# A change to a kernel

A Trainium2 kernel in raw Bass. Each change is traced through the code before it is run; then its result is given, and at the end why.

## The inputs

The reference program's inputs, by name, type and shape:

~~~text
L0_attn_x: float32 [2, 1024, 128]
L0_attn_W_qkv_v: float32 [32, 128]
L0_attn_W_qkv_u: float32 [384, 32]
L0_attn_W_o_v: float32 [32, 128]
L0_attn_W_o_u: float32 [128, 32]
L0_ffn_gate_w: float32 [128, 32]
L0_ffn_shared_gate_w: float32 [128, 256]
L0_ffn_shared_up_w: float32 [128, 256]
L0_ffn_shared_down_w: float32 [256, 128]
L0_ffn_routed_gate_w: float32 [32, 128, 256]
L0_ffn_routed_up_w: float32 [32, 128, 256]
L0_ffn_routed_down_w: float32 [32, 256, 128]
~~~

## The kernel

This version passes the check below. Parts that the changes do not touch are left out, as marked.

~~~python
from contextlib import ExitStack
import concourse.bass as bass
from concourse import mybir
F32 = mybir.dt.float32
BF16 = mybir.dt.bfloat16
I32 = mybir.dt.int32
U32 = mybir.dt.uint32
ALU = mybir.AluOpType
ACT = mybir.ActivationFunctionType
AX_X = mybir.AxisListType.X
P = 128
BANK = 512
TILES = 16
QUADS = TILES // 4
TOKENS = TILES * P
EXPERTS = 32
INNER = 256
WROW = 3 * INNER
PAGE = P // 2
TURNS = EXPERTS
SLOTS = 2 * TURNS * PAGE
assert (TOKENS - 1) // PAGE <= TURNS
ROW = P + 4
BLANKS = 4
# ... lines 25 to 30 stand in the diff
HEADS = 16
HD = 8
SEQ = 1024
GH = 4
GROUPS = 2 * HEADS // GH
UNITS = 2 * GROUPS
CHUNKS = SEQ // P
QW = 512
PARTS = 2
WEIGHED = QW // PARTS
STEPS = CHUNKS * GH
AHEAD = 8
MBLOCKS = GH * QW // P
# ... lines 44 to 55 left out
TILES_OF = ((0, TILES), (0, FIRST_TILES), (FIRST_TILES, TILES))
# ... lines 57 to 69 left out
    users, core, late = [(("m", 0), SCORE_BANKS[0])], 1, 0
# ... lines 71 to 98 left out
def ring_signals(n, j, r):
    tiles_per_ffn = len(range(r % 4, TURNS, 4))
    return 16 * n * tiles_per_ffn + 4 * (j - r % 4)
def at_least(eng, sem, value):
    if not isinstance(value, int) or value > 0:
        eng.wait_ge(sem, value)
def build(nc, x_in, w_qkv_v, w_qkv_ut, w_o_v, w_o_ut, gate_w, sh_gate, sh_up, sh_down, r_gate, r_up, r_down, out):
    def quad_rows(rows, g):
        part = rows[g // 2 * BATCH_TILES * P:(g // 2 + 1) * BATCH_TILES * P, :].rearrange("(p t) h -> p t h", t=BATCH_TILES)
        return part[:, 4 * (g % 2):4 * (g % 2) + 4, :]
    x_rows = x_in.rearrange("b s h -> (b s) h")
    out_rows = out.rearrange("b s h -> (b s) h")
    with ExitStack() as ctx:
# ... lines 112 to 116 left out
        y_dram = [nc.dram_tensor(f"y{n}", (TOKENS, P), F32, kind="Internal").ap() for n in range(2)]
        q_dram = nc.dram_tensor("q_parts", (3, P, 2 * SEQ), BF16, kind="Internal").ap()
        k_dram = nc.dram_tensor("k_parts", (3, 2 * P, SEQ), BF16, kind="Internal").ap()
        pair = [ctx.enter_context(nc.psum_tensor(f"pair{i}", [P, 2 * BANK], F32)) for i in range(2)]
        bank = [pair[i // 2][:, i % 2 * BANK:(i % 2 + 1) * BANK] for i in range(4)]
        bank += [ctx.enter_context(nc.psum_tensor(f"bank{i}", [P, BANK], F32))[:, :] for i in range(4, 8)]
        w_exp = sb("w_exp", [P, EXPERTS * WROW])
        w_sh = sb("w_sh", [P, WROW])
        gate_sb = sb("gate_sb", [P, EXPERTS])
        wv_sb = sb("wv_sb", [32, P])
        wut_sb = sb("wut_sb", [32, 3 * P])
        wov_sb = sb("wov_sb", [32, P])
        wout_sb = sb("wout_sb", [32, P])
        w_qkv = sb("w_qkv", [P, 3 * P])
        w_out = sb("w_out", [P, P])
# ... lines 132 to 138 stand in the diff
        onesb = sb("onesb", [P, P], BF16)
        iota_i = sb("iota_i", [P, EXPERTS], I32)
        rev = sb("rev", [P, EXPERTS])
        slot_tile_i = sb("slot_tile_i", [P, 1], I32)
        slot_tile = sb("slot_tile", [P, 1])
        zeros = sb("zeros", [P, EXPERTS + 1])
        empty_row = sb("empty_row", [P, ROW])
        stats = sb("stats", [P, TILES, 6])
        mv = sb("mv", [P, TILES, 2])
        var = sb("var", [P, TILES])
        seed = sb("seed", [P, TILES], I32)
        rstd = sb("rstd", [P, TILES])
        newton = sb("newton", [P, TILES])
# ... lines 152 to 176 left out
        arena = sb("arena", [P, 8 * BANK])
        silu_sb = [arena[:, i * BANK:(i + 1) * BANK] for i in range(2)]
        h_sh = [[arena[:, (2 + 2 * i + c) * BANK:(3 + 2 * i + c) * BANK] for c in range(2)] for i in range(2)]
        h_sb = [arena[:, 6 * BANK + i * INNER:6 * BANK + (i + 1) * INNER] for i in range(2)]
        hT_sb = [arena[:, 7 * BANK + i * INNER:7 * BANK + (i + 1) * INNER] for i in range(2)]
        part_sb = [arena[:, i * 768:(i + 1) * 768].bitcast(BF16).rearrange("p (c t) -> p c t", c=3) for i in range(4)]
        rest_sb = [arena[:, (6 + i) * BANK:(7 + i) * BANK] for i in range(2)]
        prob = [arena[:, i * BANK:(i + 1) * BANK] for i in range(8)]
        arena2 = sb("arena2", [P, 2, CHUNKS, GH, 32])
        flat2 = arena2[:, :, :, :, :].rearrange("p a c h d -> p (a c h d)")
        by_tile = lambda a: a.rearrange("p (t e) -> p t e", e=EXPERTS)
        v_grp = [arena2[:, i] for i in range(2)]
        v_all = sb("v_all", [P, GROUPS, CHUNKS * GH * (HD + 1)])
        v_all5 = v_all[:, :, :].rearrange("p g (c h d) -> p g c h d", c=CHUNKS, h=GH)
# ... lines 191 to 196 stand in the diff
        place = [by_tile(flat2[:, 1024:1536]), by_tile(late[1][:, 0:512])]
        onehot = [flat2[:, 1536:1792].bitcast(BF16), late[1][:, 512:768].bitcast(BF16)]
        rowmax = [sb(f"rowmax{i}", [P, MBLOCKS]) for i in range(2)]
        mrest = sb("mrest", [P, MBLOCKS])
        mpart = sb("mpart", [P, P], BF16)
        mT = sb("mT", [3 * MBLOCKS, P], BF16)
        oT = sb("oT", [P, QW])
        rden = sb("rden", [P, 4, GH])
        x_loaded = [sem(f"x_loaded{g}") for g in range(QUADS)]
        small_loaded = sem("small_loaded")
        experts_loaded = sem("experts_loaded")
        consts_ready = sem("consts_ready")
# ... lines 209 to 230 left out
        shg_ps = sem("shg_ps")
        shsilu_sb = sem("shsilu_sb")
        shh_sb = sem("shh_sb")
        shy_ps = sem("shy_ps")
        shy_added = sem("shy_added")
# ... lines 236 to 244 left out
        y_done = sem("y_done")
# ... lines 246 to 248 left out
        y_loaded = [sem(f"y_loaded{g}") for g in range(QUADS)]
# ... lines 250 to 267 left out
        score_ps = sem("score_ps")
        prob_ready = sem("prob_ready")
        pv_done = sem("pv_done")
        oT_ready = sem("oT_ready")
        o_ps = sem("o_ps")
        o_normed = sem("o_normed")
        yT_ps = sem("yT_ps")
        yT_ready = sem("yT_ready")
        proj_ps = sem("proj_ps")
        proj_added = sem("proj_added")
        stored = sem("stored")
        xn_tile = lambda t: xn[:, t, 0:P]
# ... lines 280 to 286 stand in the diff
        counts_at = (bank[4][:, 0:EXPERTS], bank[0][:, FIRST_TILES * EXPERTS:(FIRST_TILES + 1) * EXPERTS],
                     bank[3][:, 4 * EXPERTS:5 * EXPERTS])
        ring_bank = lambda kind, i: bank[BANK_OF[kind, i]]
        m_of_heads = lambda a: a.rearrange("p (a j) -> p a j", a=2)
        mpart_of = lambda c: mpart[:, 0:3 * MBLOCKS].rearrange("p (a c j) -> p a c j", a=2, c=3)[:, :, c, :]
        v_bank = lambda i: bank[(2, 3, 6, 7)[i]]
        values_src = lambda i: v_bank(i).rearrange("p (c g h d) -> p g c h d", c=4, g=HEADS // GH, h=GH)
        values_dst = lambda i, g: v_all5[:, i // 2 * GH + g, 4 * (i % 2):4 * (i % 2) + 4, :, 0:HD]
        block = ctx.enter_context(nc.Block())
        @block.sync
        def _(sp):
            for g in range(QUADS):
                sp.dma_start(xres[:, quad(g), :], quad_rows(x_rows, g)).then_inc(x_loaded[g], 16)
            for dst, src in ((gate_sb[:, :], gate_w), (w_sh[:, 0:INNER], sh_gate), (w_sh[:, INNER:2 * INNER], sh_up),
                             (w_sh[:, 2 * INNER:].rearrange("p (c h) -> p c h", c=2), sh_down.rearrange("(c p) h -> p c h", p=P)),
                             (wv_sb[:, :], w_qkv_v), (wut_sb[:, :], w_qkv_ut), (wov_sb[:, :], w_o_v), (wout_sb[:, :], w_o_ut)):
                sp.dma_start(dst, src).then_inc(small_loaded, 16)
            sp.wait_ge(consts_ready, 1)
            sp.dma_start(rows_dram[0].rearrange("(p j k) r -> p j (k r)", p=P, k=BLANKS),
# ... lines 306 to 308 left out
            for e in range(0, EXPERTS, step):
                sp.dma_start(w3[:, e:e + step, 0:INNER], r_gate[e:e + step].rearrange("e h i -> h e i")).then_inc(experts_loaded, 16)
                sp.dma_start(w3[:, e:e + step, INNER:2 * INNER], r_up[e:e + step].rearrange("e h i -> h e i")).then_inc(experts_loaded, 16)
                sp.dma_start(w3[:, e:e + step, 2 * INNER:],
                             r_down[e:e + step].rearrange("e (p c) h -> p e (c h)", c=2)).then_inc(experts_loaded, 16)
            def ffn(n):
                sp.wait_ge(scattered, 16 * TILES * (n + 1))
                def clear(j):
                    sp.dma_start(rows_dram[1][bass.ds(j * P, P), :], empty_row[:, :]).then_inc(prefilled[1], 16)
                def load(j, r):
                    at_least(sp, xeT_ps, n * TURNS + j - 3)
                    at_least(sp, ids_done, n * TURNS + j - 3)
                    sp.dma_start(xe[r][:, :], rows_dram[n].rearrange("(s q) r -> s q r", s=2)[:, bass.ds(j * PAGE, PAGE), :]).then_inc(xe_loaded[r], 16)
                for r in range(4):
                    load(r, r)
                if n == 0:
                    for r in range(4):
                        clear(r)
                with sp.Fori(1, TURNS // 4) as k:
                    for r in range(4):
                        load(4 * k + r, r)
                        if n == 0:
                            clear(4 * k + r)
# ... lines 332 to 338 stand in the diff
                    sp.wait_ge(part2_sb, i + 1)
                    if i // 2 % 2:
                        sp.dma_start(k_dram[:, b * P:(b + 1) * P, half * QW:(half + 1) * QW].rearrange("c p t -> p c t"),
                                     part_sb[i % 4]).then_inc(parts_stored[i % 4], 16)
                    else:
                        for c in range(3):
                            dst = q_dram[c, b * HALF:(b + 1) * HALF, half * 2 * QW:(half + 1) * 2 * QW]
                            sp.dma_start(dst.rearrange("r (h t) -> r h t", t=QW), part_sb[i % 4][:, c, :])\
                                .then_inc(parts_stored[i % 4], 16)
                def load_stacks(g):
                    r = g % STACKS
                    for a in range(2):
                        row = HALF * a
                        for part, n in enumerate(Q_OF_K):
# ... lines 353 to 355 left out
                            k = k_dram[part, (2 * g + a) * 2 * HD:(2 * g + a + 1) * 2 * HD, :].rearrange("(d l) t -> d (l t)", l=2)
                            sp.dma_start(q_stack[r][rows, :, :, :].rearrange("p a l t -> p (a l t)"), q).then_inc(stack_loaded[r], 16)
                            sp.dma_start(k_stack[r][rows, :, :].rearrange("p l t -> p (l t)"),
                                         k.unsqueeze(0).broadcast_to([n, HD, 2 * SEQ])).then_inc(stack_loaded[r], 16)
                def load_m(u):
                    r, half = GROUP_OF[u] % STACKS, HALF_OF[u]
                    sp.wait_ge(mT_ready, u + 1)
                    for a in range(2):
                        row = HALF * a + QK_ROWS
                        dst = q_stack[r][row:row + M_ROWS, half, :, :].rearrange("o l t -> o (l t)")
                        src = mT[a * 3 * MBLOCKS // 2:(a + 1) * 3 * MBLOCKS // 2, :]
                        sp.dma_start(dst, src).then_inc(m_loaded[u % 2], 16)
                for i in range(4):
                    store_parts(i)
                sp.wait_ge(stacks_cleared, 1)
                for i in range(4):
                    sp.wait_ge(parts_stored[i], 16 * part_stores(i))
# ... lines 373 to 379 left out
                for i in range(4):
                    sp.wait_ge(parts_stored[i], 32 * part_stores(i))
                for u in range(1, UNITS):
                    load_m(u)
                    done = (u - 1) // 2
                    if u % 2 and 1 <= done <= STACKS:
                        sp.wait_ge(pv_done, CHUNKS * 2 * done)
# ... lines 387 to 390 left out
            for g in range(QUADS):
                sp.wait_ge(out_ready, g + 1)
                sp.dma_start(quad_rows(out_rows, g), xres[:, quad(g), :]).then_inc(stored, 16)
            sp.wait_ge(stored, 16 * QUADS)
        @block.gpsimd
        def _(pool):
# ... lines 397 to 429 left out
            def ffn(n):
                pool.wait_ge(prefilled[n], 16 * (1, TURNS)[n])
# ... lines 432 to 437 left out
                def store(j, r):
                    pool.wait_ge(y_done, n * TURNS + j + 1)
                    pool.sem_inc(stores_begun, 1)
                    nc.gpsimd.indirect_dma_start(
                        y_dram[n], bass.IndirectOffsetOnAxis(slot_token[:, r:r + 1].bitcast(U32), 0),
                        yb[r % 4][:, :], None, bounds_check=TOKENS - 1, oob_is_err=False).then_inc(y_stored[r % 4], 16)
                with pool.Fori(0, TURNS // 8) as k:
                    for r in range(8):
                        store(8 * k + r, r)
            def attention():
# ... lines 448 to 455 left out
                def m_parts(u):
                    pool.wait_ge(smax_read, MBLOCKS * (u + 1))
                    at_least(pool, mT_ps, u)
# ... lines 459 to 496 left out
        def _(act):
            def xnT_out(use, g, b):
                act.wait_ge(xnT_ps, use * QUADS + g + 1)
                nc.scalar.activation(xnT[:, g * BANK:(g + 1) * BANK], b, ACT.Copy).then_inc(xnT_ready, 1)
            def transposed(use, first=0, last=QUADS):
                act.wait_ge(rstd_ready, (1, 2 + first // 2, 4)[use])
                for g in range(first, last + 1):
                    if g < last:
                        t = 4 * g + 3
                        nc.scalar.activation(xn_tile(t), xres[:, t, :], ACT.Identity, scale=rstd[:, t:t + 1],
                                             bias=shift[:, t:t + 1]).then_inc(xn_act_ready, 1)
                    if g > first:
                        xnT_out(use, g - 1, bank[(g - 1) % 2])
            def score_exp(k):
# ... lines 511 to 532 stand in the diff
                    at_least(act, gu_ps, base + j - 1)
                    nc.scalar.activation(xeT[r % 2][:, :], bank[5 + r % 2][:, 0:P], ACT.Copy).then_inc(xeT_sb, 1)
                def silu(j, r):
                    act.wait_ge(gu_ps, base + j + 1)
                    at_least(act, h_done, base + j - 1)
                    nc.scalar.activation(silu_sb[r % 2][:, 0:INNER], bank[r % 2][:, 0:INNER], ACT.Silu).then_inc(silu_done, 1)
                def y_out(j, r):
# ... lines 540 to 546 stand in the diff
                        x_out(j + 1, r + 1)
                    silu(j, r)
                    if not isinstance(j, int) or j >= 3:
                        y_out(j - 3, r + 5)
                for j in range(8):
                    turn(j, j)
                with act.Fori(1, TURNS // 8 - 1) as k:
                    for r in range(8):
                        turn(8 * k + r, r)
                for j in range(TURNS - 8, TURNS):
# ... lines 557 to 562 stand in the diff
                    nc.scalar.activation(w_qkv[:, part * P:(part + 1) * P].rearrange("p (g d l) -> p g l d", g=HEADS // 2, l=2),
# ... lines 564 to 569 stand in the diff
                    if i >= 4:
                        act.wait_ge(parts_stored[i % 4], 16 * part_stores(i))
                        act.wait_ge(part2_sb, i - 1)
                        nc.scalar.activation(rest_sb[i % 2], bank[4 + i % 4][:, :], ACT.Copy)
                    nc.scalar.activation(part_sb[i % 4][:, 0, :], bank[4 + i % 4][:, :], ACT.Copy).then_inc(part0_sb, 1)
                def part1(i):
                    if i < 4:
                        act.wait_ge(rest_ready, i + 1)
                    else:
                        act.wait_ge(rest_pool_ready, i - 3)
                    nc.scalar.activation(part_sb[i % 4][:, 1, :], rest_sb[i % 2], ACT.Copy).then_inc(part1_sb, 1)
                part0(0)
                for i in range(1, 4):
# ... lines 583 to 598 left out
                def m_out(u):
                    act.wait_ge(mT_ps, u + 1)
                    at_least(act, m_loaded[(u - 1) % 2], 32 * ((u + 1) // 2))
                    nc.scalar.activation(mT[:, :], ring_bank("m", u)[0:3 * MBLOCKS, 0:P // 2].bitcast(BF16), ACT.Copy).then_inc(mT_ready, 1)
                def yT_out(g):
                    act.wait_ge(yT_ps, g + 1)
                    nc.scalar.activation(xnT[:, g * BANK:(g + 1) * BANK], bank[1], ACT.Copy).then_inc(yT_ready, 1)
                def unit(u):
                    turns_left = UNITS - u
                    for c in range(CHUNKS):
                        for k in range(GH):
                            i = c * GH + k
                            act.wait_ge(score_ps, STEPS * u + i + 1)
                            at_least(act, pv_done, CHUNKS * u + c - 1)
# ... lines 613 to 620 left out
                def sums_out(u):
                    act.wait_ge(pv_done, CHUNKS * (u + 1))
                    at_least(act, o_ps, u)
# ... lines 624 to 631 left out
                nc.scalar.activation(escore[:, FIRST_TILES:TILES], top[:, FIRST_TILES:TILES], ACT.Silu)
# ... lines 633 to 637 left out
        def _(dve):
# ... lines 639 to 641 left out
            def add_projection(g):
                rows = xres[:, quad(g), :]
# ... lines 644 to 646 left out
            def statistics(first, last):
                for t in range(4 * first, 4 * last):
                    ins = nc.vector.bn_stats(stats[:, t, :], xres[:, t, :])
                after(ins)
                for t in range(4 * first, 4 * last):
                    ins = nc.vector.bn_aggr(mv[:, t, :], stats[:, t, :])
                after(ins)
            def inverse_std(first, last):
                tiles = slice(4 * first, 4 * last)
                v, r, h = var[:, tiles], rstd[:, tiles], newton[:, tiles]
                after(nc.vector.tensor_scalar(v, mv[:, tiles, 1], EPS, None, ALU.add))
                after(nc.vector.tensor_scalar(seed[:, tiles], v.bitcast(I32), 1, None, ALU.logical_shift_right))
                after(nc.vector.tensor_scalar(r.bitcast(I32), seed[:, tiles], -1.0, float(RSQRT_SEED), ALU.mult, ALU.add))
                for _ in range(NEWTON_STEPS):
                    after(nc.vector.scalar_tensor_tensor(out=h, in0=r, scalar=-0.5, in1=r, op0=ALU.mult, op1=ALU.mult))
                    after(nc.vector.tensor_tensor(h, h, v, ALU.mult))
                    after(nc.vector.scalar_tensor_tensor(out=r, in0=h, scalar=1.5, in1=r, op0=ALU.add, op1=ALU.mult))
            def rows(g, n):
                for t in range(4 * g, 4 * g + n):
                    ins = nc.vector.tensor_scalar(xn_tile(t), xres[:, t, :], mv[:, t, 0:1], rstd[:, t:t + 1],
                                                  ALU.subtract, ALU.mult)
                ins.then_inc(xn_ready, 1)
            def normalize(use, first=0, last=QUADS):
                if use:
# ... lines 671 to 677 stand in the diff
                    if use == 3:
                        return
                    after(ins)
                    statistics(first, last)
                else:
                    for g in range(QUADS):
                        dve.wait_ge(x_loaded[g], 16)
                        statistics(g, g + 1)
                inverse_std(first, last)
                tiles = slice(4 * first, 4 * last)
                nc.vector.scalar_tensor_tensor(out=shift[:, tiles], in0=mv[:, tiles, 0], scalar=-1.0, in1=rstd[:, tiles],
                                               op0=ALU.mult, op1=ALU.mult).then_inc(rstd_ready, 1)
                for g in range(first, last):
                    rows(g, 3)
            def sh_product(n, i):
                dve.wait_ge(shsilu_sb, 8 * n + i + 1)
                at_least(dve, shy_ps, 4 * n + i // 2 - 1)
# ... lines 695 to 701 stand in the diff
                first, last = TILES_OF[k]
                n, tiles, count = min(k, 1), slice(first, last), last - first
                logits = by_tile(bank[2])[:, tiles]
                wide = lambda a: a[:, tiles].unsqueeze(2).broadcast_to([P, count, EXPERTS])
                rev3 = rev[:, :].unsqueeze(1).broadcast_to([P, count, EXPERTS])
                if k == 1:
                    dve.wait_ge(pv_done, CHUNKS * (UNITS - 2))
                dve.wait_ge(logits_ready, k + 1)
                nc.vector.tensor_reduce(top[:, tiles], logits, AX_X, ALU.max).then_inc(top_ready, 1)
                dve.wait_ge(top_ready, k + 1)
                after(nc.vector.tensor_tensor(hit[n][:, tiles], logits, wide(top), ALU.is_equal))
                after(nc.vector.tensor_tensor(cand[n][:, tiles], hit[n][:, tiles], rev3, ALU.mult))
# ... lines 714 to 720 left out
            def weigh_rows(k):
                first, last = TILES_OF[k]
                x = xn[:, first:last, 0:P]
                after(nc.vector.tensor_tensor(x, x, score[:, first:last].unsqueeze(2).broadcast_to([P, last - first, P]), ALU.mult))
                after(nc.vector.tensor_scalar(first_slot[:, first:last], rtop[:, first:last], float(-PAGE), float(SLOTS),
# ... lines 726 to 740 left out
            def place_quad(k, g):
                n, q = min(k, 1), quad(g)
                first, _ = TILES_OF[k]
                wide = lambda a: a[:, :].unsqueeze(1).broadcast_to([P, 4, EXPERTS])
                ranks = by_tile(ranks_at[k])[:, 4 * g - first:4 * g - first + 4]
# ... lines 746 to 767 left out
            def ffn(n):
                dve.wait_ge(consts_ready, 2)
                if n == 0:
# ... lines 771 to 773 left out
                    sh_product(0, 0)
                    weigh_rows(0)
                    spare_pages(0)
                    for g in range(QUADS):
                        place_quad(0, g)
                        if g < 3:
                            sh_product(0, g + 1)
                else:
                    last = QUADS - 1
                    sh_product(1, 0)
# ... lines 784 to 786 left out
                    sh_product(1, 1)
                    inverse_std(last, QUADS)
                    tiles = quad(last)
                    nc.vector.scalar_tensor_tensor(out=shift[:, tiles], in0=mv[:, tiles, 0], scalar=-1.0, in1=rstd[:, tiles],
                                                   op0=ALU.mult, op1=ALU.mult).then_inc(rstd_ready, 1)
                    rows(last, 3)
                    sh_product(1, 2)
                    sh_product(1, 3)
                    choose(2)
                    chances(2)
                    weigh_rows(2)
                    more_pages()
# ... lines 799 to 813 stand in the diff
                    at_least(dve, y_ps, base + j - 1)
                    nc.vector.tensor_copy(hT_sb[r % 2], bank[2 + r % 2][:, 0:INNER]).then_inc(hT_done, 1)
                def product(j, r):
                    dve.wait_ge(silu_done, base + j + 1)
                    at_least(dve, hT_ps, base + j - 1)
                    by_pair = lambda a: a.rearrange("p (i c) -> p i c", c=2)
                    nc.vector.tensor_tensor(h_sb[r % 2].rearrange("p (c i) -> p i c", c=2), by_pair(bank[r % 2][:, INNER:2 * INNER]),
                                            by_pair(silu_sb[r % 2][:, 0:INNER]), ALU.mult).then_inc(h_done, 1)
                def ids(j, r):
                    dve.wait_ge(xe_loaded[r % 4], ring_signals(n, j, r) + 16)
                    at_least(dve, y_stored[r % 4], ring_signals(n, j, r) - 16)
                    nc.vector.tensor_copy(slot_token[:, r % 8:r % 8 + 1], xe[r % 4][:, P:P + 1].bitcast(I32)).then_inc(ids_done, 1)
                def turn(j, r):
                    product(j, r)
                    if not isinstance(j, int) or j >= 2:
                        hT_out(j - 2, r)
                    if not isinstance(j, int) or j + 1 < TURNS:
                        ids(j + 1, r + 1)
                ids(0, 0)
                for j in range(8):
                    turn(j, j)
                with dve.Fori(1, TURNS // 8 - 1) as k:
                    for r in range(8):
                        turn(8 * k + r, r)
                for j in range(TURNS - 8, TURNS):
# ... lines 839 to 846 stand in the diff
                    nc.vector.tensor_tensor(rest_sb[i % 2], bank[4 + i % 4][:, :], part_sb[i % 4][:, 0, :],
                                            ALU.subtract).then_inc(rest_ready, 1)
                dve.wait_ge(stacks_cleared, 1)
                for i in range(2):
                    dve.wait_ge(v_ps, i + 1)
                    src = values_src(i)
                    for g in range(HEADS // GH):
                        ins = nc.vector.tensor_copy(values_dst(i, g), src[:, g])
                    ins.then_inc(v_sb, 1)
                normalize(1, 2, 4)
                def row_max(j):
                    u, (h, t) = j // MBLOCKS, max_block(j % MBLOCKS)
                    dve.wait_ge(smax_ps, j + 1)
                    at_least(dve, mparts_ready, u - 1)
# ... lines 861 to 886 left out
                def yT_out(g):
                    dve.wait_ge(yT_ps, g + 1)
                    nc.vector.tensor_copy(xnT[:, g * BANK:(g + 1) * BANK], bank[1]).then_inc(yT_ready, 1)
                def xnT_out(g):
                    dve.wait_ge(xnT_ps, 2 * QUADS + g + 1)
                    nc.vector.tensor_copy(xnT[:, g * BANK:(g + 1) * BANK], bank[1]).then_inc(xnT_ready, 1)
# ... lines 893 to 921 left out
        def _(pe):
            pe.wait_ge(consts_ready, 2)
            def transpose_rows(use, g, b):
                pe.wait_ge(xn_ready, use * QUADS + g + 1)
                if use < 2:
                    pe.wait_ge(xn_act_ready, use * QUADS + g + 1)
# ... lines 928 to 932 left out
            def logits(n, g):
# ... lines 934 to 936 left out
                for t in range(4 * g, 4 * g + 4):
                    ins = nc.tensor.matmul(bank[2][:, t * EXPERTS:(t + 1) * EXPERTS], xnT[:, t * P:(t + 1) * P], gate_sb[:, :],
# ... lines 939 to 941 left out
            def ranks(k):
                first, last = TILES_OF[k]
                hot, own = onehot[min(k, 1)], ranks_at[k]
                here = hot[:, first * EXPERTS:last * EXPERTS]
# ... lines 946 to 953 left out
                blocks = last - first + (k == 2)
# ... lines 955 to 964 left out
            def out_transpose(g):
                pe.wait_ge(o_normed, UNITS_BEFORE[g])
                pe.wait_ge(smax_read, UNITS * MBLOCKS)
                at_least(pe, yT_ready, g)
                if g == QUADS - 1:
                    pe.wait_ge(xnT_ready, 2 * QUADS + g)
                for t in range(4):
                    ins = nc.tensor.transpose(bank[1][:, t * P:(t + 1) * P], xn_tile(4 * g + t), identf[:, :])
                ins.then_inc(yT_ps, 1)
            def project_out(g):
                pe.wait_ge(yT_ready, g + 1)
                at_least(pe, proj_added, g)
                if g == QUADS - 1:
                    pe.wait_ge(slots_ready, 2 * QUADS - 1)
                for t in range(4):
# ... lines 980 to 1004 stand in the diff
                if n == 0:
                    for g in range(QUADS):
                        at_least(pe, xnT_ready, g - 1)
                        transpose_rows(0, g, bank[g % 2])
# ... lines 1009 to 1047 stand in the diff
                    at_least(pe, xeT_sb, base + j - 1)
                    nc.tensor.transpose(bank[5 + r % 2][:, 0:P], xe[r % 4][:, 0:P], identf[:, :]).then_inc(xeT_ps, 1)
                def weights_of(j, count):
                    _, starts = nc.values_load_multi_w_load_instructions(
                        woff[0:1, bass.ds(j, count)], engines=(mybir.EngineType.PE,), min_val=0, max_val=(EXPERTS - 1) * WROW,
                        skip_runtime_bounds_check_because="VectorE takes the minimum of the expert's number and the last one's")
                    return starts
                def gate_up(j, r, e):
                    pe.wait_ge(xeT_sb, base + j + 1)
                    at_least(pe, h_done, base + j - 1)
                    nc.tensor.matmul(bank[r % 2][0:PAGE, :], xeT[r % 2][:, 0:PAGE], w_exp[:, bass.ds(e, 2 * INNER)],
                                     start=True, stop=True)
                    nc.tensor.matmul(bank[r % 2][PAGE:P, :], xeT[r % 2][:, PAGE:P], w_exp[:, j * WROW:j * WROW + 2 * INNER],
                                     start=True, stop=True).then_inc(gu_ps, 1)
                def h_transpose(j, r):
                    pe.wait_ge(h_done, base + j + 1)
                    at_least(pe, hT_done, base + j - 1)
                    for c in range(2):
                        ins = nc.tensor.transpose(bank[2 + r % 2][:, c * P:(c + 1) * P], h_sb[r % 2][:, c * P:(c + 1) * P], identf[:, :])
                    ins.then_inc(hT_ps, 1)
                def down(j, r, e):
                    pe.wait_ge(hT_done, base + j + 1)
                    at_least(pe, y_done, base + j - 1)
                    for c in range(2):
                        at = 2 * INNER + c * P
                        nc.tensor.matmul(bank[(4, 7)[r % 2]][0:PAGE, 0:P], hT_sb[r % 2][:, c * P:c * P + PAGE],
                                         w_exp[:, bass.ds(e + at, P)], start=(c == 0), stop=(c == 1))
                        ins = nc.tensor.matmul(bank[(4, 7)[r % 2]][PAGE:P, 0:P], hT_sb[r % 2][:, c * P + PAGE:(c + 1) * P],
                                               w_exp[:, j * WROW + at:j * WROW + at + P], start=(c == 0), stop=(c == 1))
# ... lines 1077 to 1083 stand in the diff
                    if j + 2 < TURNS:
                        x_transpose(j + 2, j + 2)
                    if j >= 3:
                        down(j - 3, j - 3, e_down)
                    gate_up(j + 1, j + 1, e_next)
                e = weights_of(0, 8)
                x_transpose(0, 0)
                x_transpose(1, 1)
                gate_up(0, 0, e[0])
                for j in range(7):
                    turn(j, e[j - 3] if j >= 3 else None, e[j + 1])
                for first in range(8, TURNS, 8):
                    e = weights_of(first - 4, 12)
                    for i in range(8):
                        turn(first + i - 1, e[i], e[i + 4])
                for j in range(TURNS - 4, TURNS):
# ... lines 1100 to 1109 stand in the diff
                        transpose_rows(1, g, bank[g % 2])
                def project_qk(i):
                    b, qk, half = i // 4, i // 2 % 2, i % 2
                    pe.wait_ge(xnT_ready, QUADS + 2 * b + half + 1)
                    at_least(pe, rest_ready, i - 3)
                    nc.tensor.matmul(bank[4 + i % 4][:, :], w_qkv[:, qk * P:(qk + 1) * P],
                                     xnT[:, (2 * b + half) * BANK:(2 * b + half + 1) * BANK], start=True, stop=True).then_inc(qk_ps, 1)
                def project_v(i):
                    for c in range(4):
                        t = 4 * i + c
# ... lines 1120 to 1129 stand in the diff
                for i in range(4, 8):
                    project_qk(i)
                pe.wait_ge(v_sb, 2)
                def bank_free(kind, i):
                    if USER_BEFORE[kind, i] is None:
                        if kind == "o":
                            pe.wait_ge(proj_added, QUADS - 1)
                        elif BANK_OF[kind, i] in (M_LATE, LATE_BANKS[3]):
                            pe.wait_ge(smax_read, UNITS * MBLOCKS)
                        return
                    kind, i = USER_BEFORE[kind, i]
                    if kind == "score":
                        pe.wait_ge(prob_ready, i + 1)
# ... lines 1143 to 1146 left out
                def max_scores(j, part):
# ... lines 1148 to 1150 left out
                    if part == 0:
                        if j % MBLOCKS == 0 and half == 0:
                            pe.wait_ge(stack_loaded[r], 16 * 12 * (g // STACKS + 1))
                        at_least(pe, smax_read, j - 1)
                    ins = nc.tensor.matmul(pair[j % 2][:, part * BANK:(part + 1) * BANK], q_stack[r][rows, half, l, t * P:(t + 1) * P],
                                           k_stack[r][rows, l, part * BANK:(part + 1) * BANK], start=True, stop=True)
                    if part == 1:
                        ins.then_inc(smax_ps, 1)
                def scores(u, c, k):
# ... lines 1160 to 1164 left out
                    nc.tensor.matmul(ring_bank("score", i), k_stack[r][rows, l, c * P:(c + 1) * P],
                                     q_stack[r][rows, half, l, :], start=True, stop=True).then_inc(score_ps, 1)
                def weigh(u, c, w):
                    cols = slice(w * WEIGHED, (w + 1) * WEIGHED)
                    if w == 0:
                        pe.wait_ge(prob_ready, STEPS * u + GH * (c + 1))
                        if c == 0:
                            at_least(pe, oT_ready, u)
# ... lines 1173 to 1188 left out
                def next_norm(g):
                    at_least(pe, yT_ready, QUADS - 1)
                    at_least(pe, xnT_ready, 2 * QUADS + g)
# ... lines 1192 to 1199 left out
                def unit(u):
                    pe.wait_ge(vgrp_ready, u + 1)
                    pe.wait_ge(m_loaded[u % 2], 32 * (u // 2 + 1))
                    for c in range(CHUNKS):
                        blocks = blocks_beside(u, c)
                        weighed = (u, c - 1) if c else (u - 1, CHUNKS - 1)
                        for w in range(PARTS):
                            for part in range(2):
                                for j in blocks[w:w + 1]:
                                    max_scores(j, part)
                                scores(u, c, 2 * w + part)
# ... lines 1211 to 1221 left out
                for j in range(MBLOCKS):
                    for part in range(2):
                        max_scores(j, part)
# ... lines 1225 to 1228 left out
                for j in range(MBLOCKS, MBLOCKS + AHEAD):
                    for part in range(2):
                        max_scores(j, part)
# ... lines 1232 to 1241 left out
_ORDER = ["x", "w_qkv_v", "w_qkv_ut", "w_o_v", "w_o_ut", "gate_w", "sh_gate", "sh_up", "sh_down", "r_gate", "r_up", "r_down"]
# ... lines 1243 to 1260 left out
~~~

## The check

Each version is built for the chip and then run in the instruction-level simulator with its race detector on. The run must end, and the outputs must be finite and agree with the reference within bounds. A version can fail by a data race, a semaphore race, a deadlock, NaN or inf, wrong values, a read of memory that it has not written, or a refusal by the build. The simulator fills memory that was never written with NaN and refuses most reads of bytes that still belong to an earlier tile.

## Change 1, to the kernel above

~~~diff
--- before.py
+++ after.py
@@ -25,6 +25,7 @@
 BATCH_TILES = TILES // 2
 NOWHERE = 4 * TOKENS
 EPS = 1e-5
+SH_AHEAD = (2, 3)
 RSQRT_SEED = 0x5F3759DF
 TWO_BF16_ONES = 0x3F803F80
 NEWTON_STEPS = 3
@@ -132,7 +133,6 @@
         xres = sb("xres", [P, TILES, P])
         xn = sb("xn", [P, TILES, ROW])
         xnT = sb("xnT", [P, TOKENS])
-        y_back = xnT[:, :].rearrange("p (t h) -> p t h", h=P)
         identf = sb("identf", [P, P])
         identb = sb("identb", [P, P], BF16)
         before = sb("before", [P, P], BF16)
@@ -191,6 +191,8 @@
         q_stack = [sb(f"q_stack{i}", [P, 2, 2, QW], BF16) for i in range(STACKS)]
         k_stack = [sb(f"k_stack{i}", [P, 2, SEQ], BF16) for i in range(STACKS)]
         blank_rows = q_stack[2][:, :, :, :].rearrange("p a l t -> p (a l t)").bitcast(F32)[:, 0:BLANKS * ROW]
+        y_part = lambda i: q_stack[i][:, :, :, :].rearrange("p a l t -> p (a l t)").bitcast(F32)
+        y_back = [y_part(3 * (g // 2))[:, g % 2 * BANK:(g % 2 + 1) * BANK].rearrange("p (t h) -> p t h", h=P) for g in range(QUADS)]
         late = [q_stack[i][:, :, :, :].rearrange("p a l t -> p (a l t)").bitcast(F32) for i in range(2)]
         hit = [by_tile(flat2[:, 0:512]), by_tile(late[0][:, 0:512])]
         cand = [by_tile(flat2[:, 512:1024]), by_tile(late[0][:, 512:1024])]
@@ -280,7 +282,7 @@
         quad = lambda g: slice(4 * g, 4 * g + 4)
         part_stores = lambda i: 1 if i // 2 % 2 else 3
         sh_bank = lambda n, c, part: bank[(((0, 1), (5, 6)), ((5, 7), (6, 4)))[n][c][part]]
-        shy_bank = (bank[7], bank[0])
+        shy_bank = lambda n, q: (bank[7], bank[0])[n] if q < SH_AHEAD[n] else bank[q]
         eid_row_at = (bank[4][0:1, P:2 * P], bank[3][0:1, 2 * P:3 * P])
         ranks_bank = (bank[3], bank[0], bank[3])
         ranks_at = [ranks_bank[k][:, 0:EXPERTS * (last - first)] for k, (first, last) in enumerate(TILES_OF)]
@@ -332,7 +334,7 @@
                 for i in range(4):
                     sp.wait_ge(y_stored[i], ring_signals(n + 1, i, i))
                 for g in range(QUADS):
-                    sp.dma_start(y_back[:, quad(g), :], quad_rows(y_dram[n], g)).then_inc(y_loaded[g], 16)
+                    sp.dma_start(y_back[g], quad_rows(y_dram[n], g)).then_inc(y_loaded[g], 16)
             def attention():
                 def store_parts(i):
                     b, half = i // 4, i % 2
@@ -511,22 +513,25 @@
                 first, last = TILES_OF[k]
                 act.wait_ge(top_ready, k + 1)
                 nc.scalar.activation(escore[:, first:last], top[:, first:last], ACT.Exp, scale=-1.0).then_inc(escore_ready, 1)
+            def sh_silu(n, i):
+                act.wait_ge(shg_ps, 8 * n + i + 1)
+                at_least(act, shh_sb, 8 * n + i - 1)
+                nc.scalar.activation(silu_sb[i % 2], sh_bank(n, i % 2, 0), ACT.Silu).then_inc(shsilu_sb, 1)
+            def sh_late(n):
+                for i in range(2 * SH_AHEAD[n], 2 * QUADS):
+                    sh_silu(n, i)
             def ffn(n):
-                def sh_silu(i):
-                    act.wait_ge(shg_ps, 8 * n + i + 1)
-                    at_least(act, shh_sb, 8 * n + i - 1)
-                    nc.scalar.activation(silu_sb[i % 2], sh_bank(n, i % 2, 0), ACT.Silu).then_inc(shsilu_sb, 1)
                 if n == 0:
                     transposed(0)
                     score_exp(0)
                 else:
                     for i in range(3):
-                        sh_silu(i)
+                        sh_silu(1, i)
                     transposed(2, QUADS - 1)
-                    sh_silu(3)
+                    sh_silu(1, 3)
                     score_exp(2)
-                for i in range(4 * n, 2 * QUADS):
-                    sh_silu(i)
+                for i in range(4 * n, 2 * SH_AHEAD[n]):
+                    sh_silu(n, i)
                 base = n * TURNS
                 def x_out(j, r):
                     act.wait_ge(xeT_ps, base + j + 1)
@@ -540,7 +545,7 @@
                     act.wait_ge(y_ps, base + j + 1)
                     at_least(act, y_stored[r % 4], ring_signals(n, j, r))
                     nc.scalar.activation(yb[r % 4][:, :], bank[(4, 7)[r % 2]][:, 0:P], ACT.Copy).then_inc(y_done, 1)
-                act.wait_ge(shh_sb, 8 * (n + 1))
+                act.wait_ge(shh_sb, 8 * n + 2 * SH_AHEAD[n])
                 x_out(0, 0)
                 def turn(j, r):
                     if not isinstance(j, int) or j + 1 < TURNS:
@@ -557,6 +562,8 @@
                     turn(j, j)
                 for j in range(TURNS - 3, TURNS):
                     y_out(j, j)
+                if n:
+                    sh_late(1)
             def attention():
                 act.wait_ge(weights_ps, 1)
                 for part in range(2):
@@ -564,6 +571,7 @@
                                          bank[7][:, part * P:(part + 1) * P].rearrange("p (g l d) -> p g l d", l=2, d=HD), ACT.Copy)
                 nc.scalar.activation(w_qkv[:, 2 * P:3 * P], bank[7][:, 2 * P:3 * P], ACT.Copy)
                 nc.scalar.activation(w_out[:, :], bank[7][:, 3 * P:4 * P], ACT.Copy).then_inc(weights_sb, 1)
+                sh_late(0)
                 transposed(1, 0, 2)
                 def part0(i):
                     act.wait_ge(qk_ps, i + 1)
@@ -671,7 +679,8 @@
                     for g in range(first, last):
                         x = xres[:, quad(g), :]
                         dve.wait_ge(y_loaded[g], 16 * ((use + 1) // 2))
-                        ins = nc.vector.scalar_tensor_tensor(out=x, in0=y_back[:, quad(g), :], scalar=0.5, in1=x,
+                        dve.wait_ge(shy_added, 2 * (use - 1) + g + 1)
+                        ins = nc.vector.scalar_tensor_tensor(out=x, in0=y_back[g], scalar=0.5, in1=x,
                                                              op0=ALU.mult, op1=ALU.add)
                         if use == 3:
                             ins.then_inc(out_ready, 1)
@@ -695,7 +704,7 @@
                 nc.vector.tensor_tensor(h_sh[i // 2 % 2][i % 2], sh_bank(n, i % 2, 1), silu_sb[i % 2], ALU.mult).then_inc(shh_sb, 1)
             def sh_add(n, q):
                 dve.wait_ge(shy_ps, 4 * n + q + 1)
-                nc.vector.scalar_tensor_tensor(out=xres[:, quad(q), :], in0=shy_bank[n].rearrange("p (t h) -> p t h", h=P),
+                nc.vector.scalar_tensor_tensor(out=xres[:, quad(q), :], in0=shy_bank(n, q).rearrange("p (t h) -> p t h", h=P),
                                                scalar=0.5, in1=xres[:, quad(q), :], op0=ALU.mult, op1=ALU.add)\
                     .then_inc(shy_added, 1)
             def choose(k):
@@ -799,15 +808,15 @@
                     place_quad(2, last)
                 page_owners(n)
                 sh_add(n, 0)
-                sh_product(n, 4)
+                if n:
+                    sh_product(n, 4)
                 dve.wait_ge(eid_row, n + 1)
                 nc.vector.tensor_copy(woff[:, :], eid_row_at[n]).then_inc(woff_ready, 1)
-                sh_product(n, 5)
+                if n:
+                    sh_product(n, 5)
                 sh_add(n, 1)
-                sh_product(n, 6)
-                sh_product(n, 7)
-                sh_add(n, 2)
-                sh_add(n, 3)
+                if n:
+                    sh_add(n, 2)
                 base = n * TURNS
                 def hT_out(j, r):
                     dve.wait_ge(hT_ps, base + j + 1)
@@ -839,8 +848,16 @@
                     turn(j, j)
                 for j in range(TURNS - 2, TURNS):
                     hT_out(j, j)
+                if n:
+                    sh_product(1, 6)
+                    sh_product(1, 7)
+                    sh_add(1, 3)
             def attention():
+                for i in range(2 * SH_AHEAD[0], 2 * QUADS):
+                    sh_product(0, i)
                 normalize(1, 0, 2)
+                sh_add(0, 2)
+                sh_add(0, 3)
                 for i in range(4):
                     dve.wait_ge(part0_sb, i + 1)
                     at_least(dve, part2_sb, i - 1)
@@ -980,25 +997,32 @@
                     at = (4 * g + t) * P
                     ins = nc.tensor.matmul(bank[0][:, t * P:(t + 1) * P], xnT[:, at:at + P], w_out[:, :], start=True, stop=True)
                 ins.then_inc(proj_ps, 1)
+            def sh_up(n, i, parts=(0, 1)):
+                q, c = i // 2, i % 2
+                for part in parts:
+                    if part == 0:
+                        at_least(pe, shh_sb, 8 * n + i - 1)
+                    ins = nc.tensor.matmul(sh_bank(n, c, part), w_sh[:, part * INNER + c * P:part * INNER + (c + 1) * P],
+                                           xnT[:, q * BANK:(q + 1) * BANK], start=True, stop=True)
+                    if part == 1:
+                        ins.then_inc(shg_ps, 1)
+            def sh_down(n, q, first=0, last=4):
+                pe.wait_ge(shh_sb, 8 * n + 2 * q + 2)
+                if q < SH_AHEAD[n]:
+                    at_least(pe, shy_added, 4 * n + q)
+                for t in range(first, last):
+                    for c in range(2):
+                        ins = nc.tensor.matmul(shy_bank(n, q)[:, t * P:(t + 1) * P], h_sh[q % 2][c][:, t * P:(t + 1) * P],
+                                               w_sh[:, 2 * INNER + c * P:2 * INNER + (c + 1) * P], start=(c == 0), stop=(c == 1))
+                if last == 4:
+                    ins.then_inc(shy_ps, 1)
+            def sh_late(n):
+                pe.wait_ge(y_done, TURNS * (n + 1))
+                for i in range(2 * SH_AHEAD[n], 2 * QUADS):
+                    sh_up(n, i)
+                for q in range(SH_AHEAD[n], QUADS):
+                    sh_down(n, q)
             def ffn(n):
-                def sh_up(i, parts=(0, 1)):
-                    q, c = i // 2, i % 2
-                    for part in parts:
-                        if part == 0:
-                            at_least(pe, shh_sb, 8 * n + i - 1)
-                        ins = nc.tensor.matmul(sh_bank(n, c, part), w_sh[:, part * INNER + c * P:part * INNER + (c + 1) * P],
-                                               xnT[:, q * BANK:(q + 1) * BANK], start=True, stop=True)
-                        if part == 1:
-                            ins.then_inc(shg_ps, 1)
-                def sh_down(q, first=0, last=4):
-                    pe.wait_ge(shh_sb, 8 * n + 2 * q + 2)
-                    at_least(pe, shy_added, 4 * n + q)
-                    for t in range(first, last):
-                        for c in range(2):
-                            ins = nc.tensor.matmul(shy_bank[n][:, t * P:(t + 1) * P], h_sh[q % 2][c][:, t * P:(t + 1) * P],
-                                                   w_sh[:, 2 * INNER + c * P:2 * INNER + (c + 1) * P], start=(c == 0), stop=(c == 1))
-                    if last == 4:
-                        ins.then_inc(shy_ps, 1)
                 def page_owners():
                     pe.wait_ge(eid_ready, n + 1)
                     nc.tensor.matmul(eid_row_at[n], eid[:, :], identf[:, :], start=True, stop=True).then_inc(eid_row, 1)
@@ -1009,39 +1033,35 @@
                         if g:
                             logits(0, g - 1)
                     logits(0, QUADS - 1)
-                    sh_up(0)
+                    sh_up(n, 0)
                     ranks(0)
-                    sh_up(1)
-                    sh_up(2)
-                    sh_up(3)
-                    sh_down(0)
+                    sh_up(n, 1)
+                    sh_up(n, 2)
+                    sh_up(n, 3)
+                    sh_down(n, 0)
                     page_owners()
-                    sh_up(4)
-                    sh_up(5)
                 else:
                     last = QUADS - 1
-                    sh_up(0, (0,))
+                    sh_up(n, 0, (0,))
                     out_transpose(last)
-                    sh_up(0, (1,))
+                    sh_up(n, 0, (1,))
                     project_out(last)
-                    sh_up(1)
-                    sh_up(2)
+                    sh_up(n, 1)
+                    sh_up(n, 2)
                     ranks_behind()
-                    sh_up(3)
+                    sh_up(n, 3)
                     transpose_rows(2, last, bank[1])
                     pe.wait_ge(proj_added, QUADS)
-                    sh_down(0, 0, 2)
+                    sh_down(n, 0, 0, 2)
                     logits(1, last)
-                    sh_down(0, 2, 4)
+                    sh_down(n, 0, 2, 4)
                     ranks(2)
-                    sh_up(4)
-                    sh_up(5)
+                    sh_up(n, 4)
+                    sh_up(n, 5)
                     page_owners()
-                sh_down(1)
-                sh_up(6)
-                sh_up(7)
-                sh_down(2)
-                sh_down(3)
+                sh_down(n, 1)
+                if n:
+                    sh_down(n, 2)
                 base = n * TURNS
                 def x_transpose(j, r):
                     pe.wait_ge(xe_loaded[r % 4], ring_signals(n, j, r) + 16)
@@ -1077,7 +1097,7 @@
                     ins.then_inc(y_ps, 1)
                 pe.wait_ge(woff_ready, n + 1)
                 pe.wait_ge(experts_loaded, 16 * 12)
-                pe.wait_ge(shy_added, 4 * (n + 1))
+                pe.wait_ge(shy_added, 4 * n + SH_AHEAD[n])
                 def turn(j, e_down, e_next):
                     if j >= 2:
                         h_transpose(j - 2, j - 2)
@@ -1100,10 +1120,13 @@
                     if j + 1 < TURNS:
                         h_transpose(j + 1, j + 1)
                     down(j, j, e[j - TURNS + 12])
+                if n:
+                    sh_late(1)
             def attention():
                 pe.wait_ge(y_done, TURNS)
                 nc.tensor.matmul(bank[7][:, 0:3 * P], wv_sb[:, :], wut_sb[:, :], start=True, stop=True)
                 nc.tensor.matmul(bank[7][:, 3 * P:4 * P], wov_sb[:, :], wout_sb[:, :], start=True, stop=True).then_inc(weights_ps, 1)
+                sh_late(0)
                 def sequence_rows(b):
                     for g in (2 * b, 2 * b + 1):
                         at_least(pe, xnT_ready, QUADS + g - 1)
@@ -1120,10 +1143,12 @@
                         ins = nc.tensor.matmul(v_bank(i)[:, c * P:(c + 1) * P], xnT[:, t * P:(t + 1) * P],
                                                w_qkv[:, 2 * P:3 * P], start=True, stop=True)
                     ins.then_inc(v_ps, 1)
+                pe.wait_ge(shh_sb, 2 * QUADS)
                 sequence_rows(0)
                 pe.wait_ge(weights_sb, 1)
                 for i in range(4):
                     project_qk(i)
+                pe.wait_ge(shy_added, QUADS)
                 project_v(0)
                 project_v(1)
                 sequence_rows(1)
~~~

### Trace

1. The diff, hunk by hunk.
 - `SH_AHEAD = (2, 3)` is a new constant.
 - `y_back` leaves `xnT`. It becomes four views, two in `q_stack[0]` and two in `q_stack[3]`.
 - `shy_bank(n, q)`: n=0 gives bank 7 for q 0,1 and banks 2,3 for q 2,3. n=1 gives bank 0 for q 0..2 and bank 3 for q 3.
 - SP loads `y_back[g]`.
 - ACT: `sh_silu(n, i)` is hoisted and `sh_late` is added. The wait becomes `8 * n + 2 * SH_AHEAD[n]`. The late calls stand at the end of `ffn(1)` and after `weights_sb` in `attention`.
 - DVE: `normalize` waits on `shy_added`. Products 4..7 and adds 2,3 of n=0 move into `attention`. Products 6,7 and add 3 of n=1 move behind the turns.
 - PE: `sh_up` and `sh_down` are hoisted and `sh_late` is added, the `shy_added` wait before the turns is lowered, and waits on `shh_sb` and `shy_added` are added in `attention`.

2. Do the new views fit? `q_stack[i]` holds 2*2*512 bf16, or 1024 fp32 per partition. g=0,1 take columns 0:512 and 512:1024 of stack 0, and g=2,3 the same of stack 3. 512 splits into 4 tiles of 128, the shape of `quad_rows`. Stack 3 must exist, and `STACKS` is left out. `1 <= done <= STACKS` reloads once per finished group; 8 groups give `GROUPS - STACKS == STACKS`, so 4. No tensor is added.

3. Early part, n=0. PE issues ups 0..3, down 0, owners, down 1. Up 3 needs `shh_sb` 2. Down 1 needs `shh_sb` 4 and `shy_added` 1. DVE runs products 0..3, add 0 (`shy_ps` 1), `woff`, add 1 (`shy_ps` 2). ACT runs silu 0..3, then waits for `shh_sb` 4. PE waits for `shy_added` 2. Nothing here awaits a moved product.
 Banks 0,1,5,6 were read by silu and products 0..3, which precede add 1 on DVE and are signalled. Bank 7 was read by adds 0,1. The first `gate_up`, `x_transpose` and `down` may therefore write. ACT's routed silu into `silu_sb[0]` is covered by `shh_sb` 4.

4. Late part, n=0. PE waits `y_done` 32, writes the weights into bank 7, then runs up 4 (`shh_sb` 3), up 5 (4), up 6 (5), up 7 (6), down 2 (6), down 3 (8).
 ACT: `weights_sb`, then silu 4..7, where silu 6 needs `shh_sb` 5. DVE: product 4 needs `shsilu_sb` 5 and `shy_ps` 1; product 6 needs `shsilu_sb` 7 and `shy_ps` 2. The chain advances 4, 5, 6, 7 with no cycle.
 Are banks 0,1,5,6 free? `y_done` 32 stands behind `y_ps`, `hT_done` and `h_done` 32, so every routed read is over. Down 2 into bank 2 and down 3 into bank 3 follow `hT_done` 32, already awaited by `down(31)`.
 `silu_sb[0]` was last read by routed product 30, and the same chain orders ACT behind it.

5. Does `xnT` still hold the normalized tokens at ups 4..7? These read columns 1024:2048. Formerly the y load overwrote them; now it goes to the stacks. The next printed writer is ACT's `xnT_out(1, ...)`, behind `xnT_ps`, which PE signals after `sh_late`. The same holds for quad 3 in n=1.

6. Arena overlap in attention. `part_sb[0..3]` spans columns 0:3072, which is exactly `silu_sb` plus `h_sh`. `part0(0)` waits `qk_ps` 1. PE issues that matmul after down 3 and after `pe.wait_ge(shh_sb, 2 * QUADS)`. The Trainium skill says MATMULs start and complete in program order, so the `h_sh` reads are over; `shh_sb` 8 covers DVE's silu reads. No writer gets in early.

7. PSUM in attention. `sequence_rows(0)` writes banks 0,1 after `shh_sb` 8, which covers the last ACT and DVE reads. `project_qk` uses banks 4..7; bank 7 waits for `weights_sb`. `project_v` writes banks 2,3, which adds 2,3 read; `pe.wait_ge(shy_added, QUADS)` stands before it. Does that wait form a cycle? DVE reaches adds 2,3 after `normalize(1, 0, 2)`, which needs `y_loaded[0..1]` and `shy_added` 1,2. SP's loads need only `y_stored`. There is no cycle.

8. `normalize` counts. use=1: 2*0+g+1 is 1,2 for the first call and 3,4 for the second, which follows adds 2,3. use=3: 5..8, and total adds are 8. `y_loaded` reaches 16 then 32 as before. The `shy_added` wait also covers DVE's in-place read after write on `xres`, which the Trainium skill says needs a semaphore.

9. n=1 early. Up 4 needs `shh_sb` 11, up 5 needs 12. Down 1 needs 12 and `shy_added` 5; down 2 needs 14 and `shy_added` 6. DVE: add 0, product 4 (`shy_ps` 5), `woff`, product 5, add 1 (6), add 2 (7). ACT gives silu 4,5. `eid_row` precedes down 1 on PE and needs nothing later. PE starts the turns at `shy_added` 7, so bank 0 is free.

10. n=1 late. Up 6 writes banks 5,7 and up 7 banks 6,4, after `y_done` 64. Product 6 needs `shy_ps` 6, which covers down 1's reads of `h_sh[1]`. Down 3 writes bank 3 at `shh_sb` 16. Add 3 waits `shy_ps` 8. All three engines have matching tails.

11. The new residents of `q_stack`. For n=1, stack 0 held `hit[1]` and `cand[1]`, consumed by routing before the last quad's scatters, and stack 3's attention reads precede ffn(1). For n=0, `load_stacks(0)` overwrites `y_back[0..1]`. It follows `parts_stored`, behind `part2_sb`, behind `qk_ps`, behind `xn_ready` of `normalize(1, 0, 2)`, so it is ordered.
 `load_stacks(3)` against `y_back[2..3]`, read in `normalize(1, 2, 4)`, is harder. If it stands before `store_parts(4)`, nothing printed orders it. Lines 373 to 379 are left out. If it stands behind `store_parts(4..7)`, `part2_sb` 5 closes it. Placing the late half in the last stack fits that order.

12. Could Pool's work behind `stacks_cleared` write `q_stack[0]` or `[3]` while y sits there? Lines 448 to 455 are left out. DVE and SP wait on it for `v_all` and the stacks. The printed q loads cover the QK rows and `load_m` the M rows, so q rows need no clearing if the hidden `rows` stop there. This stays open.

13. Weighing. Every printed count, bank and arena overlap closes, and no deadlock appears. The riskiest new access is the y load into `q_stack[3]`; the line that would close it is `sp.wait_ge(part2_sb, i + 1)` in `store_parts(4)`, if it comes first. Should the version fail, a data race on a stack is the likely form. The forecast is a pass.

Verdict before the run: it passes the check (chance of passing: 66 in 100).

### Result

The version passed the check. It also gave the right result on a Trainium2 chip.

## Why change 1 passed

A near version failed with a data race:

~~~text
PsumBankConflict: PSUM bank conflict (core 0): PE WRITE(pair1) and the earlier DVE READ(pair1) both use PSUM bank 2, partitions 0-31, and nothing orders them: the earlier instruction is DVE instruction #239 and engine PE is only synchronized with DVE instructions through #238.
[cut]
~~~

From that version to this one:

~~~diff
--- before.py
+++ after.py
@@ -680,4 +680,5 @@
                         x = xres[:, quad(g), :]
                         dve.wait_ge(y_loaded[g], 16 * ((use + 1) // 2))
+                        dve.wait_ge(shy_added, 2 * (use - 1) + g + 1)
                         ins = nc.vector.scalar_tensor_tensor(out=x, in0=y_back[g], scalar=0.5, in1=x,
                                                              op0=ALU.mult, op1=ALU.add)
@@ -1148,4 +1149,5 @@
                 for i in range(4):
                     project_qk(i)
+                pe.wait_ge(shy_added, QUADS)
                 project_v(0)
                 project_v(1)
~~~

The easiest place to break is PSUM bank 2 in attention. Change 1 makes `shy_bank(0, 2)` return `bank[2]`, the first half of `pair[1]`. `sh_add(0, 2)` now reads it on VectorE after `normalize(1, 0, 2)`, and `project_v(0)` writes the same bank, since `v_bank(0)` is `bank[2]`.

The earlier waits do not cover that read. `shh_sb` 8 comes from the products, which precede `normalize(1, 0, 2)`. The transposes of `sequence_rows(0)` wait on `xn_ready`, whose last increment there comes from that normalize's final row instruction. `project_qk(0..3)` waits for nothing later on VectorE, because `at_least(pe, rest_ready, i - 3)` is empty.

The line that orders it is `pe.wait_ge(shy_added, QUADS)`: 4 means that adds 2 and 3 have both read banks 2 and 3. The near version lacks it. Its message says a PE write of pair1, bank 2, meets DVE instruction #239 while PE is synchronized only through #238. Likely #238 is the last row instruction and #239 is `sh_add(0, 2)`, with `project_v(0)` the writer.

The message gives the checker's rule. The PSUM skill page gives the chip's: a TensorE write and a VectorE read of one bank and quadrant at once is an error. The near version on a chip is not run.

The trace in hindsight. The forecast was right, and step 7 decided it: it put adds 2,3 and `project_v` on banks 2,3, named `pe.wait_ge(shy_added, QUADS)`, and checked that it closes no cycle. 

Steps 2 and 11 inferred `STACKS` as 4 and the place of `load_stacks(3)` from left-out lines; step 12 left Pool's clearing open. The simulator pass shows no race or bad read there, without showing which hidden line orders them. The separate chip run gave the right result.

Step 13 ranked the `q_stack[3]` load as riskiest and guessed a race on a stack; the near version's race was in PSUM bank 2, which step 7 had already closed.

To carry over. When a read of a PSUM bank is moved later on its engine, check the bank's next writer for a wait on a signal attached to that read or to a later compute instruction or drain of its engine; signals from instructions ahead of the read do not cover it.
